# A change to a kernel

A Trainium2 kernel in raw Bass. Each change is traced through the code before it is run; then its result is given, and at the end why.

## The inputs

The reference program's inputs, by name, type and shape:

~~~text
L0_attn_x: float32 [16, 256, 128]
L0_attn_qkv_w: float32 [384, 128]
L0_attn_qkv_b: float32 [384]
L0_attn_out_w: float32 [128, 128]
L0_attn_out_b: float32 [128]
L0_ffn_W_in: float32 [128, 128]
L0_ffn_in_norm_w: float32 [128]
L0_ffn_Wr: float32 [8, 128]
L0_ffn_expert_bias: float32 [8]
L0_ffn_Wg: float32 [8, 512, 128]
L0_ffn_Wu: float32 [8, 512, 128]
L0_ffn_Wd: float32 [8, 128, 512]
L0_ffn_enorm_w: float32 [8, 128]
L0_ffn_out_norm_w: float32 [128]
L0_ffn_W_out: float32 [128, 128]
L0_c: float32 [16, 128]
L0_wmod: float32 [128, 768]
~~~

## The kernel

This version passes the check below. Parts that the changes do not touch are left out, as marked.

~~~python
from contextlib import ExitStack
import numpy as np
import concourse.bass as bass
from concourse import mybir
F32 = mybir.dt.float32
F16 = mybir.dt.float16
BF16 = mybir.dt.bfloat16
I32 = mybir.dt.int32
U32 = mybir.dt.uint32
ALU = mybir.AluOpType
ACT = mybir.ActivationFunctionType
AX = mybir.AxisListType
P = 128
B, L, D = 16, 256, 128
H, HD = 16, 8
NT = L // P
TOK = B * L
E, F, K = 8, 512, 2
FC = F // P
HE = HD + 1
STATE = HE * D
# ... lines 22 to 35 left out
YW = D + 1
HSCALE = 2.0 ** 11
SA, CA, GA, SB, CB, GB = range(6)
WN = 8
WC = 2 * E * F // WN
DN = 4
DC = E * FC * D // DN
C_ID, C_TRI, C_ONES, C_STRICT = 0, P, 2 * P, 3 * P
C_REG, C_IOTA = 4 * P, 4 * P + E
# ... lines 45 to 47 left out
C_SEL = C_T + TURNS * TURN
C_ONEB = C_SEL + 2 * P - H
C_END = C_ONEB + B
def shape_constants():
# ... lines 52 to 66 left out
    place = (token * K + np.arange(K)).reshape(P, -1).astype(np.uint32)
# ... lines 68 to 71 left out
W_IN = W_OUT + D
# ... lines 73 to 75 left out
W_BQ, W_INNORM, W_ONORM = (W_LAST + D + i for i in range(3))
W_END = W_ONORM + 1
def block_kernel(nc, x, c_wmod, weights_all, qkv_b, out_b, e_bias, wguT, wdT, e_norm, consts, place, filler, out):
    ctx = ExitStack()
    with ctx:
        def sb(name, shape, dt=F32):
            return ctx.enter_context(nc.sbuf_tensor(name, shape, dt))
        def sem(name):
            return ctx.enter_context(nc.semaphore(name))
# ... lines 85 to 92 left out
        cst = sb("cst", [P, C_END])
        place_sb = sb("place_sb", [P, B * NT * K], U32)
        ident, tri, ones, strict = (cst[:, c:c + P] for c in (C_ID, C_TRI, C_ONES, C_STRICT))
# ... lines 96 to 101 left out
        wqkv, wo, wr, w_in_rows, wout = (small[:, c:c + n] for c, n in (
            (W_QKV, 3 * D), (W_OUT, D), (W_R, E), (W_IN_ROWS, D), (W_LAST, D)))
        w_in = small[:, W_IN:W_IN + D + E]
        bq, innorm, onorm = (small[:, c:c + 1] for c in (W_BQ, W_INNORM, W_ONORM))
        bkv = sb("bkv", [3, 2 * D])
        bkv_part = sb("bkv_part", [3, 3, 2 * D], BF16)
        bkv3 = sb("bkv3", [3, 2 * D], BF16)
        bo = sb("bo", [P, D])
        bo_ga = sb("bo_ga", [B, D])
        bo_ga_part = sb("bo_ga_part", [B, 3, D], BF16)
        bo_ga3 = sb("bo_ga3", [96, D], BF16)
        oneb = sb("oneb", [96, B], BF16)
        wrn = sb("wrn", [P, E])
        ebias = sb("ebias", [P, E])
# ... lines 116 to 119 left out
        wd = sb("wd", [P, E * FC * D])
        wd_hi, wd_lo = (late[:, i * E * FC * D // 2:(i + 1) * E * FC * D // 2].bitcast(F16) for i in range(2))
        wd_junk = w_lo[:, 2 * E * F - DC:]
        wd_sq = sb("wd_sq", [P, DN])
# ... lines 124 to 128 left out
        woutn = sb("woutn", [P, D])
        mod_cols = sb("mod_cols", [P, 4 * B])
        gates_bc = sb("gates_bc", [P, B * 2 * D])
# ... lines 132 to 138 left out
        gate_row, clamp_a, clamp_s = (sb(n, [B, 2 * D]) for n in ("gate_row", "clamp_a", "clamp_s"))
        st = sb("st", [P, 2, NT, 6])
        mv = sb("mv", [P, 2, NT, 2])
        sd = sb("sd", [P, 2, NT])
        rs = sb("rs", [P, 2, NT])
        nmr = sb("nmr", [P, 2, NT])
# ... lines 145 to 151 left out
        prod = sb("prod", [P, NT, STATE])
# ... lines 153 to 171 left out
        oh_all = sb("oh_all", [P, B + 1, NT * K + 1, E], BF16)
        oh_lr = prod[:].rearrange("p t s -> p (t s)")[:, 8 * P:8 * P + B * NT * K * E].rearrange(
            "p (b t k e) -> p b t k e", t=NT, k=K, e=E)
        score = sb("score", [P, 2, NT, E])
        m8 = sb("m8", [P, 2, NT, 8])
        i8 = sb("i8", [P, 2, NT, 8], U32)
        region16 = sb("region16", [1, NT, E], BF16)
        ones16 = sb("ones16", [P, P], BF16)
# ... lines 180 to 185 stand in the diff
        wmaxs = sb("wmaxs", [P, WN])
        innorm_abs = sb("innorm_abs", [P, 1])
        w_by = sb("w_by", [P, 1])
        wmax = sb("wmax", [P, 1])
# ... lines 190 to 213 left out
        ident16 = sb("ident16", [P, P], F16)
# ... lines 215 to 230 left out
        bk = [ctx.enter_context(nc.psum_tensor(f"bank{i}", [P, 512], F32)) for i in range(8)]
        T, G, U, Y = bk[0:2], [b[:] for b in bk[2:4]], [b[:] for b in bk[4:6]], [b[:] for b in bk[6:8]]
        CUM = bk[0:3]
        TB, KV, ND, FFN, UB = bk[3:8]
        LOADS = [(0, 2), (2, 4), (4, 8), (8, B)]
        DEN = CUM[2][:, THIRD * P:THIRD * P + NT * 2 * H]
        RANK = FFN[:, L:L + NT * E]
        IOTA_PS, EBIAS_PS = (UB[:, NT * (D + E) + i * E:NT * (D + E) + (i + 1) * E] for i in range(2))
        UL = UB[:, 0:NT * (D + E)].rearrange("p (t d) -> p t d", t=NT)
        x_first, x_rest, c_ld, bkv_ld, w_ld, wgu_ld, moe_ld, filled = (
            sem(n) for n in ("x_first", "x_rest", "c_ld", "bkv_ld", "w_ld", "wgu_ld", "moe_ld", "filled"))
        eps_set = sem("eps_set")
        sc_done, modcol_ps, modcol_done = sem("sc_done"), sem("modcol_ps"), sem("modcol_done")
        gate_ps, clamped, gate_done, gates_out, gates_in = (
            sem(n) for n in ("gate_ps", "clamped", "gate_done", "gates_out", "gates_in"))
        bias_part = sem("bias_part")
        bo_part, bo_done = sem("bo_part"), sem("bo_done")
        w_small, router_ps, router_done = sem("w_small"), sem("router_ps"), sem("router_done")
        ln_mv, ln_sd, ln_rs, ln_nm, xn_done = (sem(n) for n in ("ln_mv", "ln_sd", "ln_rs", "ln_nm", "xn_done"))
        turn_ps, hT_done = sem("turn_ps"), sem("hT_done")
        kv_ps, q_ps, q_raw_done, k_raw_done, q_done, k_done = (
            sem(n) for n in ("kv_ps", "q_ps", "q_raw_done", "k_raw_done", "q_done", "k_done"))
        kv_done = [sem(f"kv_done_{t}") for t in range(NT)]
        cum_ps = [[sem(f"cum_ps_{t}_{c}") for c in range(3)] for t in range(NT)]
        cum_used = [[sem(f"cum_used_{t}_{c}") for c in range(3)] for t in range(NT)]
        s0_done, nd_ps, den_done, rden_done, rdenT_ps, rdenT_done = (
            sem(n) for n in ("s0_done", "nd_ps", "den_done", "rden_done", "rdenT_ps", "rdenT_done"))
        attnT_done, wo_done, x1_ps, x1_done = (sem(n) for n in ("attnT_done", "wo_done", "x1_ps", "x1_done"))
        ln2_mv, ln2_sd, ln2_rs, ln2_nm, xn2_done = (
            sem(n) for n in ("ln2_mv", "ln2_sd", "ln2_rs", "ln2_nm", "xn2_done"))
        h2T_done, u_ps, ssq_done, rms_done, rrs_done = (
            sem(n) for n in ("h2T_done", "u_ps", "ssq_done", "rms_done", "rrs_done"))
        hi_done, lo_done, rows_done = (sem(n) for n in ("hi_done", "lo_done", "rows_done"))
        ln_st, ln2_st = two("ln_st"), sem("ln2_st")
        scattered, yb_ld, stored = two("scattered"), [sem(f"yb_ld{i}") for i in range(4)], two("stored")
        lr_done, score_done, max_done, idx_done, oh_done = (
            sem(n) for n in ("lr_done", "score_done", "max_done", "idx_done", "oh_done"))
        count_done, rank_ps, ohs_done, pos_done = (
            sem(n) for n in ("count_done", "rank_ps", "ohs_done", "pos_done"))
        ph2, total_ps, tail_done, table_done, wmaxs_done, wmax_done, wscale_done, whi_done, wlo_done = (
            sem(n) for n in ("ph2", "total_ps", "tail_done", "table_done", "wmaxs_done", "wmax_done",
                             "wscale_done", "whi_done", "wlo_done"))
        wpow_done = sem("wpow_done")
        gate_diff, gate_sig = sem("gate_diff"), sem("gate_sig")
        wdsq_done, wsums_done, wnorm_ps, wnorm_done, wdby_done, wdhi_done, wdlo_done = (
            sem(n) for n in ("wdsq_done", "wsums_done", "wnorm_ps", "wnorm_done", "wdby_done", "wdhi_done", "wdlo_done"))
        slot_ld, y_scat, y_done = four("slot_ld"), four("y_scat"), four("y_done")
        guhi_done, gulo_done = sem("guhi_done"), sem("gulo_done")
        slotT_ps, hT3_done, g_ps, u3_ps, sg_done, gu_done, y_ps, ysq_done = (
            sem(n) for n in ("slotT_ps", "hT3_done", "g_ps", "u3_ps", "sg_done", "gu_done", "y_ps", "ysq_done"))
        rms4_done, rinv4_done, coef_done = sem("rms4_done"), sem("rinv4_done"), sem("coef_done")
        half_done, mix_done, mixT_ps, mixT_done = (sem(n) for n in ("half_done", "mix_done", "mixT_ps", "mixT_done"))
# ... lines 283 to 293 stand in the diff
            return oh_all[:, bass.ds(b, 1), 0:NT * K, :].rearrange("p o (t k) e -> p (o t) k e", k=K)
        def yb_of(b, t, k):
            return yb[:, bass.ds(b * NT + t, 1), k, 0:D].rearrange("p o d -> p (o d)")
        def again(n):
            return not (isinstance(n, int) and n <= 1)
        def batch_of_turn(i, j):
            return 4 * i + j, j % 2, 2 * i + j // 2 + 1
        def again_turn(i):
            return not (isinstance(i, int) and i == 0)
# ... lines 303 to 314 left out
        def _(sp):
            xv = x.rearrange("b (t p) d -> p (b t) d", p=P)
            xs = x_all[:].rearrange("p (n d) -> p n d", d=D)
            sp.dma_start(c_wmod_sb[:], c_wmod).then_inc(c_ld, 16)
            sp.dma_start(xs[:, 0:2 * NT, :], xv[:, 0:2 * NT, :]).then_inc(x_first, 16)
# ... lines 320 to 334 stand in the diff
            sp.wait_ge(tail_done, 1)
            tail_regs = [sp.alloc_register(f"tail{e}") for e in range(E // 2)]
            sp.load(tail_regs, tail[0:1, 0:E // 2])
            for e in range(E // 2):
                row = sp.snap(tail_regs[e], min_val=0, max_val=E * REGION - R)
                sp.dma_start(hbuf[bass.ds(row, R), :], filler[e * R:(e + 1) * R, :]).then_inc(filled, 16)
            sp.wait_ge(scattered[0], 16 * NT * K * (B // 2))
            sp.wait_ge(scattered[1], 16 * NT * K * (B // 2))
            sp.wait_ge(filled, 16 * (E + 1))
            sp.wait_ge(table_done, 1)
            row_regs = [sp.alloc_register(f"tile_row{s}") for s in range(TURN)]
            def load_tiles(i, tiles=TURN):
                sp.load(row_regs, tile_row[0:1, bass.ds(TURN * i, TURN)])
                for s in range(tiles):
                    row = sp.snap(row_regs[s], min_val=0, max_val=HROWS - R)
                    if again_turn(i):
                        sp.wait_ge(hT3_done, TURN * i + s - 3)
                    sp.dma_start(slots[:, s], hbuf[bass.ds(row, R), :].rearrange("(p j) w -> p j w", j=RB)).then_inc(
# ... lines 353 to 357 left out
            for s in range(TURN):
                sp.wait_ge(y_scat[s], 16 * RB * (TURNS if s < LAST else TURNS - 1))
# ... lines 360 to 362 left out
            def store(b, p):
                sp.wait_ge(ob_done, b + 1)
                sp.dma_start(out[bass.ds(b, 1), :, :].rearrange("o (t p) d -> p (o t) d", p=P),
                             ob[:, p]).then_inc(stored[p], 16)
            with sp.Fori(0, B // 2) as i:
                for p in range(2):
                    store(2 * i + p, p)
            for p in range(2):
                sp.wait_ge(stored[p], 16 * (B // 2))
        @block.gpsimd
        def _(pool):
            nc.gpsimd.memset(eps_ln[:], LN_EPS)
            nc.gpsimd.memset(eps_f[:], F_EPS)
# ... lines 376 to 388 stand in the diff
            pool.wait_ge(bias_part, 8)
# ... lines 390 to 403 stand in the diff
                if rte is not None:
                    pool.wait_ge(x1_done, rte[0] + 1)
                if qkv is not None:
                    b, p, n = qkv
                    pool.wait_ge(k_done, b + 1)
                    for t in range(NT):
                        kvt = kv[:, p, t, :].rearrange("p (e h d) -> p e h d", e=HE, d=HD)
                        k_in = kvt[:, HD:HE, :, :].to_broadcast([P, HD, H, HD])
# ... lines 412 to 422 stand in the diff
                        n = B // WO_CHUNKS
                        ga = gates_bc[:].rearrange("p (b g d) -> p b g d", g=2, d=D)[:, b * n:(b + 1) * n, 0, :]
                        nc.gpsimd.tensor_tensor(ga, ga, wo.unsqueeze(1).to_broadcast([P, n, D]),
                                                ALU.mult).then_inc(wo_done, 1)
                if rte is not None:
# ... lines 428 to 431 left out
                    nc.gpsimd.tensor_copy(rows[:, p, :, :, D:HW].rearrange("p t k o -> p (t k) o"),
                                          place_sb[:, bass.ds(b * NT * K, NT * K)].unsqueeze(2)).then_inc(rows_done, 1)
# ... lines 434 to 436 left out
                    for t in range(NT):
                        for k in range(K):
                            pool.indirect_dma_start(
# ... lines 440 to 445 stand in the diff
                for r in range(RB):
                    pool.indirect_dma_start(
                        ybuf, bass.IndirectOffsetOnAxis(ap=to_place[:, s, r:r + 1], axis=0),
# ... lines 449 to 454 left out
            def halve(b, p, n):
                if again(n):
                    pool.wait_ge(mix_done, b - 1)
                nc.gpsimd.tensor_tensor(half[:, p], yb[:, bass.ds(b * NT, NT), 0, 0:D],
                                        coef[:, bass.ds(b * NT, NT), 0:1].to_broadcast([P, NT, D]),
                                        ALU.mult).then_inc(half_done, 1)
            pool.wait_ge(coef_done, 1)
            for i in range(2):
                for j in range(4):
                    for g, (first, _) in enumerate(LOADS):
                        if first == 4 * i + j and g:
# ... lines 466 to 471 left out
        @block.scalar
        def _(act):
            act.wait_ge(c_ld, 16)
# ... lines 475 to 483 stand in the diff
                    last = nc.scalar.activation(xn_[:, p, t, :], x_all[:, bass.ds(b * L + t * P, P)], ACT.Identity,
                                                bias=nmr_[:, p, t:t + 1], scale=rs_[:, p, t:t + 1])
                last.then_inc(done, 1)
            def step(nrm, qkv, att, prj, inp, rte):
                if nrm is not None:
                    b, p, n = nrm
                    act.wait_ge(ln_mv, b + 1)
                    nc.scalar.activation(sd[:, p, :], mv[:, p, :, 1], ACT.Sqrt,
                                         bias=eps_ln[:]).then_inc(ln_sd, 1)
# ... lines 493 to 502 left out
                if qkv is not None:
                    b, p, n = qkv
                    if not again(n):
                        act.wait_ge(modcol_done, 1)
                    act.wait_ge(turn_ps, b + 1)
                    nc.scalar.activation(hT[:, p, :], TB[:, L:2 * L], ACT.Identity,
                                         bias=mod_cols[:, bass.ds(b, 1)],
                                         scale=mod_cols[:, bass.ds(B + b, 1)]).then_inc(hT_done, 1)
                if inp is not None:
                    b, p, n = inp
                    act.wait_ge(turn_ps, b + 4)
                    nc.scalar.activation(h2T[:, p, :], TB[:, 0:L], ACT.Identity,
                                         bias=mod_cols[:, bass.ds(2 * B + b, 1)],
                                         scale=mod_cols[:, bass.ds(3 * B + b, 1)]).then_inc(h2T_done, 1)
                if prj is not None:
# ... lines 518 to 521 left out
                    nc.scalar.activation(rdenT[:], ND[:, L:2 * L], ACT.Copy).then_inc(rdenT_done, 1)
# ... lines 523 to 533 left out
                if qkv is not None:
                    b, p, n = qkv
                    act.wait_ge(q_ps, b + 1)
                    if again(n):
                        act.wait_ge(nd_ps, b - 1)
                    nc.scalar.activation(q_raw[:], TB[:, 0:L], ACT.Relu, bias=bq).then_inc(q_raw_done, 1)
                    act.wait_ge(q_raw_done, b + 1)
# ... lines 541 to 546 stand in the diff
                    nc.scalar.activation(w_hi[:, w], wgu[:, w], ACT.Copy, scale=w_by[:]).then_inc(whi_done, 1)
# ... lines 548 to 559 stand in the diff
                    nc.scalar.activation(wnorm[:, 1:2], KV[:, 1:2], ACT.Sqrt).then_inc(wnorm_done, 1)
                if prj is not None:
                    b, p, n = prj
                    act.wait_ge(ln2_mv, b + 1)
                    nc.scalar.activation(sd2[:, p, :], mv2[:, p, :, 1], ACT.Sqrt,
                                         bias=eps_ln[:]).then_inc(ln2_sd, 1)
                if inp is not None:
                    b, p, n = inp
                    act.wait_ge(u_ps, b + 1)
                    for t in range(NT):
                        last = nc.scalar.activation(junk[:], UL[:, t, 0:D], ACT.Square,
                                                    accum_out=ssq[:, p, t:t + 1])
                        last.then_inc(ssq_done, 1)
                        act.wait_ge(ssq_done, NT * b + t + 1)
                    nc.scalar.activation(rms[:, p, :], ssq[:, p, :], ACT.Sqrt, bias=eps_rms_h[:],
                                         scale=1.0 / D / HSCALE ** 2).then_inc(rms_done, 1)
# ... lines 576 to 579 left out
            def projection_high(c):
                if c == 0:
                    act.wait_ge(wdby_done, 1)
                nc.scalar.activation(wd_hi[:, c * DC:(c + 1) * DC], wd[:, c * DC:(c + 1) * DC], ACT.Copy,
                                     scale=wd_by[:]).then_inc(wdhi_done, 1)
# ... lines 585 to 595 left out
            nc.scalar.activation(gate_all[:, :, 1], ldiff[:], ACT.Sigmoid, scale=-1.0).then_inc(gate_sig, 1)
            def gate(t, s, i, h):
# ... lines 598 to 600 left out
                nc.scalar.activation(sg[:, h, :], G[h], ACT.Silu, scale=descale[:]).then_inc(sg_done, 1)
            def high_part(t, s, i, h):
# ... lines 603 to 605 left out
                nc.scalar.activation(gu_hi[:, s % 2, h, :], gu[:, h, :], ACT.Copy).then_inc(guhi_done, 1)
            def square(t, s, i):
                act.wait_ge(y_ps, t + 1)
                for r in range(RB):
                    if not (isinstance(t, int) and t == 0 and r == 0):
                        act.wait_ge(ysq_done, RB * t + r)
                    nc.scalar.activation(junk3[:], Y[s % 2][:, r * D:(r + 1) * D], ACT.Square, scale=ydesc[:],
                                         accum_out=yt[:, s, r, D:YW]).then_inc(ysq_done, 1)
# ... lines 614 to 629 left out
            def rms_of_rows(g):
                act.wait_ge(yb_ld[g], 16)
                w = slice(LOADS[g][0] * NT, LOADS[g][1] * NT)
                nc.scalar.activation(rms4[:, w], yb[:, w, :, D], ACT.Sqrt, bias=eps_rms[:],
                                     scale=1.0 / D).then_inc(rms4_done, 1)
            def norm_out(b, p, n):
# ... lines 636 to 638 left out
                for t in range(NT):
                    nc.scalar.activation(junk[:], mix[:, p, t, :], ACT.Square,
                                         accum_out=ssq4[:, p, t:t + 1]).then_inc(ssq4_done, 1)
# ... lines 642 to 645 left out
                nc.scalar.activation(mixT[:, p, :], bk[p][:, 0:L], ACT.Copy).then_inc(mixT_done, 1)
                nc.scalar.activation(rms5[:, p, :], ssq4[:, p, :], ACT.Sqrt, bias=eps_rms[:],
                                     scale=1.0 / D).then_inc(rms5_done, 1)
# ... lines 649 to 651 left out
                if b in (0, 2, 5):
                    rms_of_rows((0, 2, 5).index(b) + 1)
            with act.Fori(2, B // 4) as i:
                for j in range(4):
# ... lines 656 to 690 stand in the diff
                for t in range(NT):
                    last = nc.vector.bn_stats(st_[:, p, t, :], x_all[:, bass.ds(b * L + t * P, P)])
                last.then_inc(st_done, 1)
            def norm_mean(st_, mv_, st_done, st_count, mv_done, p):
                alone()
                dve.wait_ge(st_done, st_count)
                for t in range(NT):
                    last = nc.vector.bn_aggr(mv_[:, p, t, :], st_[:, p, t, :])
                last.then_inc(mv_done, 1)
            def norm_inv(b, sd_, rs_, sd_done, rs_done, p):
                dve.wait_ge(sd_done, b + 1)
                nc.vector.reciprocal(rs_[:, p, :], sd_[:, p, :]).then_inc(rs_done, 1)
            def norm_shift(b, mv_, rs_, nmr_, rs_done, nm_done, p):
                dve.wait_ge(rs_done, b + 1)
                for t in range(NT):
# ... lines 706 to 711 stand in the diff
                    dve.wait_ge(q_done, b + 1)
                for cc in range(3):
                    dve.wait_ge(cum_ps[t][cc], b + 1)
                    if cc == 0 and t == 0 and (again(n) or p == 1):
                        dve.wait_ge(nd_ps, b)
                    cum = CUM[cc][:, 0:THIRD * P].rearrange("p (e i) -> p e i", i=P)
                    if t == 0:
                        nc.vector.tensor_tensor(s0[:, cc * THIRD:(cc + 1) * THIRD, :],
                                                cum[:, :, P - 1:P].to_broadcast([P, THIRD, H]),
                                                blk.unsqueeze(1).to_broadcast([P, THIRD, H]),
                                                ALU.mult).then_inc(s0_done, 1)
                    nc.vector.tensor_tensor(
                        prod[:, t, cc * THIRD * P:(cc + 1) * THIRD * P].rearrange("p (e i) -> p e i", i=P), cum,
                        qT[:, p, t * P:(t + 1) * P].unsqueeze(1).to_broadcast([P, THIRD, P]),
                        ALU.mult).then_inc(cum_used[t][cc], 1)
            def logits(b, p):
                dve.wait_ge(hi_done, b + 1)
                nc.vector.tensor_tensor(lr_all[:, bass.ds(b * NT, NT)], UL[:, :, D:D + E],
                                        rrs[:, p, :].unsqueeze(2).to_broadcast([P, NT, E]),
                                        ALU.mult).then_inc(lr_done, 1)
            def scores(b, p):
                dve.wait_ge(lr_done, b + 1)
                nc.vector.tensor_tensor(score[:, p], lr_all[:, bass.ds(b * NT, NT)],
                                        EBIAS_PS.unsqueeze(1).to_broadcast([P, NT, E]),
                                        ALU.add).then_inc(score_done, 1)
# ... lines 737 to 786 left out
            def projection_weights(s):
                if s == B:
                    dve.wait_ge(wdsq_done, DN)
                    nc.vector.tensor_reduce(wsums[:, 1:2], wd_sq[:], AX.X, ALU.add).then_inc(wsums_done, 1)
                elif s == NORM_STEP:
# ... lines 792 to 798 left out
                    nc.vector.tensor_scalar(wd_by[:], dinv[:], 2.0 ** 14, None, ALU.mult).then_inc(wdby_done, 1)
            def weights(s):
                if isinstance(s, int) and s in MAX_STEPS:
# ... lines 802 to 807 left out
                    if s == MAX_STEPS[-1]:
                        dve.wait_ge(wmaxs_done, WN)
                        then(nc.vector.tensor_reduce(wmax[:], wmaxs[:], AX.X, ALU.max))
                        nc.vector.tensor_tensor(wmax[:], wmax[:], innorm_abs[:], ALU.mult).then_inc(wmax_done, 1)
                        dve.wait_ge(wmax_done, 1)
                        nc.vector.tensor_tensor(wsums[:, 0:1], wmax[:], wmax[:], ALU.mult).then_inc(wsums_done, 1)
                elif not isinstance(s, int):
                    dve.wait_ge(whi_done, s - SCALE_STEP)
                    w = bass.ds(s * WC - (SCALE_STEP + 1) * WC, WC)
                    nc.vector.scalar_tensor_tensor(w_lo[:, w], wgu[:, w], w_by[:], w_hi[:, w], ALU.mult,
                                                   ALU.subtract).then_inc(wlo_done, 1)
            def weight_power(att):
                dve.wait_ge(cum_ps[0][0], att[0] + 1)
# ... lines 821 to 824 left out
            def weight_scale(att):
                dve.wait_ge(cum_ps[1][0], att[0] + 1)
                then(nc.vector.tensor_copy(wpow[:], MAX_ALL))
                then(nc.vector.reciprocal(wscale[:], wpow[:]))
                then(nc.vector.tensor_scalar(descale[:], wpow[:], 2.0 ** -14 / HSCALE, None, ALU.mult))
                nc.vector.tensor_scalar(w_by[:], wscale[:], 2.0 ** 14, innorm, ALU.mult,
                                        ALU.mult).then_inc(wscale_done, 1)
            def step(nrm, _qkv, att, prj, inp, rte):
                nb, np_, nn = nrm or (None,) * 3
# ... lines 834 to 848 stand in the diff
                if prj is not None:
                    dve.wait_ge(den_done, jb + 1)
                    nc.vector.reciprocal(rden[:], den[:]).then_inc(rden_done, 1)
                scale = isinstance(nb, int) and nb == SCALE_STEP
                if att is not None:
                    if scale:
                        weight_power(att)
                    running_products(att, 0)
                if prj is not None:
# ... lines 858 to 860 left out
                    nc.vector.tensor_tensor(attnT[:, jp, :], ND[:, 0:L], rdenT[:], ALU.mult).then_inc(attnT_done, 1)
                if rte is not None:
                    logits(rb, rp)
# ... lines 864 to 874 stand in the diff
                if prj is not None:
                    dve.wait_ge(x1_ps, jb + 1)
                    xb = x_all[:, bass.ds(jb * L, L)]
                    nc.vector.tensor_tensor(xb, FFN[:, 0:L], xb, ALU.add).then_inc(x1_done, 1)
                    alone()
                    dve.wait_ge(x1_done, jb + 1)
                    norm_stats(jb, st2, ln2_st, jp)
                    norm_mean(st2, mv2, ln2_st, jb + 1, ln2_mv, jp)
                if att is not None:
                    if scale:
# ... lines 885 to 1042 left out
        def _(pe):
            mm = nc.tensor.matmul
            pe.wait_ge(sc_done, 1)
            for j, part in enumerate((SA, CA, SB, CB)):
                last = mm(UB[:, j * B:(j + 1) * B], wmod_sb[:, part * D:(part + 1) * D], sc[:], start=True, stop=True)
            last.then_inc(modcol_ps, 1)
# ... lines 1049 to 1056 stand in the diff
                return min(b, B) if isinstance(b, int) else b
            def running_state(att, t, scale):
                b, p, n = att
                if not scale:
                    pe.wait_ge(kv_done[t], b + 1)
                for cc in range(3):
                    if t:
                        pe.wait_ge(cum_used[t - 1][cc], b + 1)
                    elif not first(b):
                        pe.wait_ge(cum_used[NT - 1][cc], b)
                    elif cc == 0:
                        pe.wait_ge(gate_done, 1)
                    if scale and cc == 0:
                        if t == 0:
                            pe.wait_ge(wmax_done, 1)
                            mm(MAX_ROW, wmax[:], ident, start=True, stop=True)
                        else:
                            pe.wait_ge(wpow_done, 1)
                            mm(MAX_ALL, ones[0:1, :], wpow_row[:], start=True, stop=True)
                        pe.wait_ge(kv_done[t], b + 1)
                    if t == 0 and cc == 2 and not first(b):
                        pe.wait_ge(den_done, b)
                    for j in range(THIRD):
                        e = cc * THIRD + j
                        last = mm(CUM[cc][:, j * P:(j + 1) * P], kv[:, p, t, e * D:(e + 1) * D], tri,
                                  start=True, stop=True)
                    last.then_inc(cum_ps[t][cc], 1)
            def head_sums(att, t):
# ... lines 1085 to 1088 left out
                if t == 0:
                    if not first(b):
                        pe.wait_ge(attnT_done, b)
                    else:
                        pe.wait_ge(router_done, 1)
# ... lines 1094 to 1098 left out
                for r in range(2):
                    for c in range(4):
                        e = 2 * c + r
                        mm(num[32 * c:32 * c + 32], sel[r], prod[:, t, e * P:(e + 1) * P],
                           start=(t == 0 and r == 0), stop=(r == 1))
                if t == NT - 1:
                    twice = blk.unsqueeze(1).to_broadcast([P, 2, H])
                    den_of = DEN.rearrange("p (t c h) -> p t c h", t=NT, c=2)
                    mm(den_of[:, 0], prod[:, 0, HD * P:HE * P], twice, start=True, stop=True)
                    mm(den_of[:, 1], prod[:, 1, HD * P:HE * P], twice, start=True, stop=False)
                    mm(den_of[:, 1], q, s0[:, HD:HE, :].to_broadcast([P, 2, H]), start=False,
# ... lines 1110 to 1116 stand in the diff
                    pe.wait_ge(wsums_done, 2)
                    mm(KV[:, 0:2], ones, wsums[:], start=True, stop=True).then_inc(wnorm_ps, 1)
                if inp is not None:
                    b, p, n = inp
                    pe.wait_ge(xn2_done, b + 1)
                    pe.wait_ge(q_done, done_by(b + 3))
                    for t in range(NT):
                        last = nc.tensor.transpose(TB[:, t * P:(t + 1) * P], xn2[:, p, t, :], ident)
                if qkv is not None:
                    b, p, n = qkv
# ... lines 1127 to 1132 stand in the diff
                    last.then_inc(turn_ps, 1)
                if prj is not None:
                    pe.wait_ge(rden_done, prj[0] + 1)
                    for t in range(NT):
                        for c in range(4):
                            last = mm(ND[32 * c:32 * c + 32, L + t * P:L + (t + 1) * P], rden[:, t, :], ident,
                                      start=True, stop=True)
                    last.then_inc(rdenT_ps, 1)
                if qkv is not None:
# ... lines 1142 to 1154 stand in the diff
                    last.then_inc(kv_ps, 1)
                if qkv is not None:
                    b, p, n = qkv
# ... lines 1158 to 1163 stand in the diff
                    if first(b):
                        pe.wait_ge(bo_done, 3)
                    pe.wait_ge(wo_done, b // (B // WO_CHUNKS) + 1 if isinstance(b, int) else WO_CHUNKS)
                    if not first(b):
                        pe.wait_ge(x1_done, b)
                    if rte is not None and not first(rte[0]):
                        pe.wait_ge(ohs_done, rte[0])
                    mm(FFN[:, 0:L].rearrange("p (t d) -> p t d", t=NT), oneb[:, bass.ds(b, 1)].to_broadcast([96, P]),
                       bo_ga3[:].unsqueeze(1).to_broadcast([96, NT, D]), start=True, stop=False)
# ... lines 1173 to 1194 left out
                if inp is not None:
# ... lines 1196 to 1199 left out
                    else:
                        pe.wait_ge(modcol_done, 1)
# ... lines 1202 to 1309 left out
def kernel(L0_attn_x, L0_attn_qkv_w, L0_attn_qkv_b, L0_attn_out_w, L0_attn_out_b, L0_ffn_W_in, L0_ffn_in_norm_w,
# ... lines 1311 to 1318 left out
    consts, place, filler = shape_constants()
# ... lines 1320 to 1344 left out
~~~

## The check

Each version is built for the chip and then run in the instruction-level simulator with its race detector on. The run must end, and the outputs must be finite and agree with the reference within bounds. A version can fail by a data race, a semaphore race, a deadlock, NaN or inf, wrong values, a read of memory that it has not written, or a refusal by the build. The simulator fills memory that was never written with NaN and refuses most reads of bytes that still belong to an earlier tile. The race detector takes semaphore waits and drains, with what follows from them, as order. Queue order serves between TensorE's matmuls and transposes, except in the row-tile case below; on another engine it does not order a compute instruction's write after an earlier compute instruction's read, whatever the distance. It also counts as data races, when nothing orders them, two engines on one PSUM bank and 32-partition quadrant, reads included; two matmuls from different row tiles of one tiling mode into one bank and quadrant; and two Pool instructions in which different Q7 cores both read or both write the same 16 partitions, the cores being counted from each operand's start partition. A wait on an engine's compute instruction covers its earlier compute instructions. Most reads of SBUF or PSUM bytes last written under another tensor's name are refused, padding included.

## Change 1, to the kernel above

~~~diff
--- before.py
+++ after.py
@@ -180,6 +180,7 @@
         strict16 = sb("strict16", [P, P], BF16)
         ohs = sb("ohs", [P, 2, NT, K, E])
         pos = sb("pos", [P, 2, NT * K], U32)
+        bkv_rest = prod[0:3, 0, 0:2 * D]
         spare = prod[0:1].rearrange("o t s -> o (t s)")
         tcmp, tge, tgn = (spare[:, a:a + n * m].rearrange("o (n m) -> o n m", m=m) for a, n, m in (
             (0, E, TOK // R), (E * TOK // R, TURNS * TURN, E), (E * TOK // R + TURNS * TURN * E, TURNS * TURN, E)))
@@ -283,11 +284,12 @@
         ssq4_done, rms5_done, rinv5_done, wgb_done, o_ps, ob_done = (
             sem(n) for n in ("ssq4_done", "rms5_done", "rinv5_done", "wgb_done", "o_ps", "ob_done"))
         SCALE_STEP = B - WN - 1
+        X_MID = 6
         WO_CHUNKS = 4
-        MAX_STEPS = range(SCALE_STEP - 5, SCALE_STEP - 1)
+        MAX_STEPS = range(SCALE_STEP - 4, SCALE_STEP)
         MAX_ROW = CUM[0][0:1, THIRD * P:THIRD * P + P]
         MAX_ALL = CUM[0][:, THIRD * P:THIRD * P + 1]
-        SQUARE_STEPS = range(B - WN - 4, B - WN)
+        SQUARE_STEPS = range(B - WN - DN // 2, B - WN)
         NORM_STEP = B + 1
         block = ctx.enter_context(nc.Block())
         def one_hots(b):
@@ -320,15 +322,16 @@
             sp.dma_start(bkv[:], qkv_b[:, D:3 * D].to_broadcast([3, 2 * D])).then_inc(bkv_ld, 16)
             sp.dma_start(cst[:], consts).then_inc(w_ld, 16)
             sp.dma_start(small[:], weights_all).then_inc(w_ld, 16)
-            sp.dma_start(bo[:], out_b.to_broadcast([P, D])).then_inc(w_ld, 16)
-            sp.dma_start(ebias[:], e_bias.to_broadcast([P, E])).then_inc(w_ld, 16)
-            sp.dma_start(place_sb[:], place).then_inc(w_ld, 16)
-            sp.dma_start(xs[:, 2 * NT:, :], xv[:, 2 * NT:, :]).then_inc(x_rest, 16)
+            sp.dma_start(bo[:], out_b.to_broadcast([P, D])).then_inc(bkv_ld, 16)
+            sp.dma_start(xs[:, 2 * NT:X_MID * NT, :], xv[:, 2 * NT:X_MID * NT, :]).then_inc(x_first, 16)
+            sp.dma_start(ebias[:], e_bias.to_broadcast([P, E])).then_inc(x_rest, 16)
+            sp.dma_start(place_sb[:], place).then_inc(x_rest, 16)
             sp.wait_ge(gate_done, 1)
             sp.dma_start(gbuf.rearrange("o (b g) -> (o b) g", b=B), gate_row[:]).then_inc(gates_out, 16)
             sp.wait_ge(gates_out, 16)
             sp.dma_start(gates_bc[:], gbuf.to_broadcast([P, B * 2 * D])).then_inc(gates_in, 16)
             sp.dma_start(wgu, wguT).then_inc(wgu_ld, 16)
+            sp.dma_start(xs[:, X_MID * NT:, :], xv[:, X_MID * NT:, :]).then_inc(x_rest, 16)
             sp.dma_start(wd[:], wdT).then_inc(moe_ld, 16)
             sp.dma_start(enorm[:], e_norm.to_broadcast([P, E * D])).then_inc(moe_ld, 16)
             sp.dma_start(hbuf[E * REGION:HROWS, :], filler[E * R:, :]).then_inc(filled, 16)
@@ -376,13 +379,14 @@
             nc.gpsimd.memset(bo_ga3[:], 0.0)
             nc.gpsimd.memset(eps_rms_h[:], RMS_EPS / HSCALE ** 2)
             nc.gpsimd.memset(eps_rms[:], RMS_EPS).then_inc(eps_set, 1)
-            pool.wait_ge(bkv_ld, 16)
+            pool.wait_ge(bkv_ld, 32)
             for i in range(3):
-                nc.gpsimd.tensor_copy(bkv_part[:, i], bkv[:]).then_inc(bias_part, 1)
+                nc.gpsimd.tensor_copy(bkv_part[:, i], (bkv_rest if i else bkv[:])).then_inc(bias_part, 1)
                 pool.wait_ge(bias_part, 2 * i + 1)
-                nc.gpsimd.tensor_tensor(bkv[:], bkv[:], bkv_part[:, i], ALU.subtract).then_inc(bias_part, 1)
+                nc.gpsimd.tensor_tensor(bkv_rest, (bkv_rest if i else bkv[:]), bkv_part[:, i],
+                                        ALU.subtract).then_inc(bias_part, 1)
                 pool.wait_ge(bias_part, 2 * i + 2)
-            pool.wait_ge(w_ld, 16 * 5)
+            pool.wait_ge(w_ld, 32)
             for i in range(3):
                 nc.gpsimd.tensor_tensor(bkv_part[:, i], bkv_part[:, i], ident[0:3, i:i + 1].to_broadcast([3, 2 * D]),
                                         ALU.mult).then_inc(bias_part, 1)
@@ -390,14 +394,15 @@
             nc.gpsimd.tensor_tensor(bkv3[:], bkv_part[:, 0], bkv_part[:, 1], ALU.add).then_inc(bias_part, 1)
             pool.wait_ge(bias_part, 10)
             nc.gpsimd.tensor_tensor(bkv3[:], bkv3[:], bkv_part[:, 2], ALU.add).then_inc(bias_part, 1)
-            pool.wait_ge(gate_done, 1)
-            nc.gpsimd.tensor_tensor(bo_ga[:], bo[0:B, :], gate_row[:, 0:D], ALU.mult).then_inc(bo_part, 1)
-            for i in range(3):
-                pool.wait_ge(bo_part, 2 * i + 1)
-                nc.gpsimd.tensor_copy(bo_ga_part[:, i], bo_ga[:]).then_inc(bo_part, 1)
-                if i < 2:
-                    pool.wait_ge(bo_part, 2 * i + 2)
-                    nc.gpsimd.tensor_tensor(bo_ga[:], bo_ga[:], bo_ga_part[:, i], ALU.subtract).then_inc(bo_part, 1)
+            def out_bias_parts():
+                pool.wait_ge(gate_done, 1)
+                nc.gpsimd.tensor_tensor(bo_ga[:], bo[0:B, :], gate_row[:, 0:D], ALU.mult).then_inc(bo_part, 1)
+                for i in range(3):
+                    pool.wait_ge(bo_part, 2 * i + 1)
+                    nc.gpsimd.tensor_copy(bo_ga_part[:, i], bo_ga[:]).then_inc(bo_part, 1)
+                    if i < 2:
+                        pool.wait_ge(bo_part, 2 * i + 2)
+                        nc.gpsimd.tensor_tensor(bo_ga[:], bo_ga[:], bo_ga_part[:, i], ALU.subtract).then_inc(bo_part, 1)
             def alone():
                 pool.wait_ge(eps_set, 1)
             def step(nrm, qkv, _att, _prj, _inp, rte):
@@ -412,11 +417,8 @@
                         v_in = v[:, p, t, :].rearrange("p (h e) -> p e h", e=HD).unsqueeze(3)
                         nc.gpsimd.tensor_tensor(kvt[:, 0:HD, :, :], k_in, v_in.to_broadcast([P, HD, H, HD]),
                                                 ALU.mult).then_inc(kv_done[t], 1)
-                    if isinstance(b, int) and b == 1:
-                        pool.wait_ge(w_small, 2)
-                        gb = gates_bc[:].rearrange("p (b g d) -> p b g d", g=2, d=D)[:, :, 1, :]
-                        nc.gpsimd.tensor_tensor(gb, gb, woutn[:].unsqueeze(1).to_broadcast([P, B, D]),
-                                                ALU.mult).then_inc(wgb_done, 1)
+                    if isinstance(b, int) and b == 0:
+                        out_bias_parts()
                     if isinstance(b, int) and b < WO_CHUNKS:
                         if b == 0:
                             pool.wait_ge(gates_in, 16)
@@ -440,6 +442,10 @@
                                 hbuf, bass.IndirectOffsetOnAxis(ap=pos[:, p, t * K + k:t * K + k + 1], axis=0),
                                 rows[:, p, t, k, :], None).then_inc(scattered[p], 16)
             pipelined(pool, step)
+            pool.wait_ge(w_small, 2)
+            pool.wait_ge(wdlo_done, DN)
+            gb = gates_bc[:].rearrange("p (b g d) -> p b g d", g=2, d=D)[:, :, 1, :]
+            nc.gpsimd.tensor_tensor(gb, gb, woutn[:].unsqueeze(1).to_broadcast([P, B, D]), ALU.mult).then_inc(wgb_done, 1)
             def scatter_tile(s, n):
                 alone()
                 pool.wait_ge(y_done[s], n)
@@ -475,9 +481,6 @@
             nc.scalar.activation(sc[:], cT_sb, ACT.Silu).then_inc(sc_done, 1)
             act.wait_ge(eps_set, 1)
             nc.scalar.activation(junk[:, 0:1], eps_ln[:], ACT.Sqrt)
-            act.wait_ge(bo_part, 6)
-            for i in range(3):
-                nc.scalar.activation(bo_ga3[32 * i:32 * i + B, :], bo_ga_part[:, i], ACT.Copy).then_inc(bo_done, 1)
             def norm(b, p, rs_, nmr_, xn_, nm_done, done):
                 act.wait_ge(nm_done, b + 1)
                 for t in range(NT):
@@ -541,6 +544,11 @@
                     nc.scalar.activation(qT[:, p, :], q_raw[:], ACT.Identity, bias=eps_f[:]).then_inc(q_done, 1)
                 if nrm is not None:
                     norm(nrm[0], nrm[1], rs, nmr, xn, ln_nm, xn_done)
+                if qkv is not None and isinstance(qkv[0], int) and qkv[0] == 1:
+                    act.wait_ge(bo_part, 6)
+                    for i in range(3):
+                        nc.scalar.activation(bo_ga3[32 * i:32 * i + B, :], bo_ga_part[:, i],
+                                             ACT.Copy).then_inc(bo_done, 1)
                 if nrm is not None and not isinstance(nrm[0], int):
                     act.wait_ge(wscale_done, 1)
                     w = bass.ds(nrm[0] * WC - (SCALE_STEP + 1) * WC, WC)
@@ -548,12 +556,12 @@
                 s = nrm[0] if nrm is not None else qkv[0] + 1 if qkv is not None else att[0] + 2 if att is not None else (
                     prj[0] + 3 if prj is not None else inp[0] + 4 if inp is not None else rte[0] + 5)
                 if isinstance(s, int) and s in SQUARE_STEPS:
-                    c = s - SQUARE_STEPS[0]
-                    if c == 0:
+                    if s == SQUARE_STEPS[0]:
                         act.wait_ge(moe_ld, 32)
-                    nc.scalar.activation(wd_junk, wd[:, c * DC:(c + 1) * DC], ACT.Square,
-                                         accum_out=wd_sq[:, c:c + 1]).then_inc(wdsq_done, 1)
-                    act.wait_ge(wdsq_done, c + 1)
+                    for c in range(2 * (s - SQUARE_STEPS[0]), 2 * (s - SQUARE_STEPS[0]) + 2):
+                        nc.scalar.activation(wd_junk, wd[:, c * DC:(c + 1) * DC], ACT.Square,
+                                             accum_out=wd_sq[:, c:c + 1]).then_inc(wdsq_done, 1)
+                        act.wait_ge(wdsq_done, c + 1)
                 if isinstance(s, int) and s == NORM_STEP:
                     act.wait_ge(wnorm_ps, 1)
                     nc.scalar.activation(wnorm[:, 0:1], KV[:, 0:1], ACT.Copy)
@@ -656,35 +664,6 @@
                     norm_out(*batch_of_turn(i, j))
         @block.vector
         def _(dve):
-            dve.wait_ge(modcol_ps, 1)
-            mc = mod_cols[:].rearrange("p (g k b) -> p g k b", g=2, k=2)
-            mp = UB[:, 0:4 * B].rearrange("p (g k b) -> p g k b", g=2, k=2)
-            nc.vector.tensor_copy(mc[:, :, 0, :], mp[:, :, 0, :])
-            nc.vector.tensor_scalar(mc[:, :, 1, :], mp[:, :, 1, :], 1.0, None, ALU.add).then_inc(modcol_done, 1)
-            g = CUM[0][0:B, 0:2 * D]
-            dve.wait_ge(gate_ps, 1)
-            nc.vector.tensor_scalar(clamp_a[:], g, -1.0, 0.25, ALU.mult, ALU.max).then_inc(clamped, 1)
-            nc.vector.tensor_scalar(clamp_s[:], g, 0.0, 2.0, ALU.is_ge, ALU.mult).then_inc(clamped, 1)
-            dve.wait_ge(clamped, 2)
-            nc.vector.tensor_tensor(clamp_a[:], clamp_a[:], g, ALU.max).then_inc(clamped, 1)
-            dve.wait_ge(clamped, 3)
-            nc.vector.scalar_tensor_tensor(gate_row[:], clamp_s[:], -1.0, clamp_a[:],
-                                           ALU.add, ALU.mult).then_inc(gate_done, 1)
-            dve.wait_ge(w_ld, 16 * 5)
-            nc.vector.tensor_scalar(wrn[:], wr, innorm, None, ALU.mult).then_inc(w_small, 1)
-            nc.vector.tensor_scalar(woutn[:], wout, onorm, None, ALU.mult).then_inc(w_small, 1)
-            nc.vector.tensor_copy(ident16[:], ident)
-            nc.vector.tensor_scalar(innorm_abs[:], innorm, -1.0, innorm, ALU.mult, ALU.max)
-            nc.vector.memset(oh_all[:, 0, NT * K, :], 0.0)
-            nc.vector.tensor_copy(region16[:], cst[0:1, C_REG:C_REG + E].unsqueeze(1).to_broadcast([1, NT, E]))
-            dve.wait_ge(modcol_ps, 1)
-            nc.vector.tensor_copy(IOTA_PS, cst[:, C_IOTA:C_IOTA + E])
-            nc.vector.tensor_copy(EBIAS_PS, ebias[:])
-            nc.vector.tensor_copy(oneb[:], cst[0:96, C_ONEB:C_ONEB + B])
-            nc.vector.tensor_copy(ones16[:], ones)
-            nc.vector.tensor_copy(strict16[:], strict).then_inc(w_small, 1)
-            dve.wait_ge(router_ps, 1)
-            nc.vector.tensor_scalar(w_in[:, D:D + E], ND[:, 0:E], 1.0 / HSCALE, None, ALU.mult).then_inc(router_done, 1)
             def alone():
                 dve.wait_ge(w_small, 3)
             def norm_stats(b, st_, st_done, p):
@@ -706,6 +685,41 @@
                     last = nc.vector.tensor_scalar(nmr_[:, p, t:t + 1], mv_[:, p, t, 0:1], -1.0, rs_[:, p, t:t + 1],
                                                    ALU.mult, ALU.mult)
                 last.then_inc(nm_done, 1)
+            dve.wait_ge(x_first, 16)
+            for b in range(2):
+                norm_stats(b, st, ln_st[b], b)
+                dve.wait_ge(ln_st[b], 1)
+                for t in range(NT):
+                    last = nc.vector.bn_aggr(mv[:, b, t, :], st[:, b, t, :])
+                last.then_inc(ln_mv, 1)
+            norm_inv(0, sd, rs, ln_sd, ln_rs, 0)
+            norm_shift(0, mv, rs, nmr, ln_rs, ln_nm, 0)
+            dve.wait_ge(modcol_ps, 1)
+            mc = mod_cols[:].rearrange("p (g k b) -> p g k b", g=2, k=2)
+            mp = UB[:, 0:4 * B].rearrange("p (g k b) -> p g k b", g=2, k=2)
+            nc.vector.tensor_copy(mc[:, :, 0, :], mp[:, :, 0, :])
+            nc.vector.tensor_scalar(mc[:, :, 1, :], mp[:, :, 1, :], 1.0, None, ALU.add).then_inc(modcol_done, 1)
+            g = CUM[0][0:B, 0:2 * D]
+            dve.wait_ge(gate_ps, 1)
+            nc.vector.tensor_scalar(clamp_a[:], g, -1.0, 0.25, ALU.mult, ALU.max).then_inc(clamped, 1)
+            nc.vector.tensor_scalar(clamp_s[:], g, 0.0, 2.0, ALU.is_ge, ALU.mult).then_inc(clamped, 1)
+            dve.wait_ge(clamped, 2)
+            nc.vector.tensor_tensor(clamp_a[:], clamp_a[:], g, ALU.max).then_inc(clamped, 1)
+            dve.wait_ge(clamped, 3)
+            nc.vector.scalar_tensor_tensor(gate_row[:], clamp_s[:], -1.0, clamp_a[:],
+                                           ALU.add, ALU.mult).then_inc(gate_done, 1)
+            dve.wait_ge(w_ld, 32)
+            nc.vector.tensor_scalar(wrn[:], wr, innorm, None, ALU.mult).then_inc(w_small, 1)
+            nc.vector.tensor_scalar(woutn[:], wout, onorm, None, ALU.mult).then_inc(w_small, 1)
+            nc.vector.tensor_copy(ident16[:], ident)
+            nc.vector.tensor_scalar(innorm_abs[:], innorm, -1.0, innorm, ALU.mult, ALU.max)
+            nc.vector.memset(oh_all[:, 0, NT * K, :], 0.0)
+            nc.vector.tensor_copy(region16[:], cst[0:1, C_REG:C_REG + E].unsqueeze(1).to_broadcast([1, NT, E]))
+            dve.wait_ge(modcol_ps, 1)
+            nc.vector.tensor_copy(IOTA_PS, cst[:, C_IOTA:C_IOTA + E])
+            nc.vector.tensor_copy(oneb[:], cst[0:96, C_ONEB:C_ONEB + B])
+            nc.vector.tensor_copy(ones16[:], ones)
+            nc.vector.tensor_copy(strict16[:], strict).then_inc(w_small, 1)
             def running_products(att, t):
                 b, p, n = att
                 if t == 0:
@@ -834,15 +848,23 @@
                 jb, jp, _jn = prj or (None,) * 3
                 rb, rp, rn = rte or (None,) * 3
                 if nrm is not None:
-                    if isinstance(nb, int):
-                        dve.wait_ge(x_first if nb < 2 else x_rest, 16)
-                    norm_stats(nb, st, ln_st[np_], np_)
+                    if isinstance(nb, int) and nb >= 2:
+                        dve.wait_ge(x_first if nb < X_MID else x_rest, 32 if nb < X_MID else 48)
+                    if not isinstance(nb, int) or nb >= 2:
+                        norm_stats(nb, st, ln_st[np_], np_)
                 if prj is not None:
                     dve.wait_ge(nd_ps, jb + 1)
                     nc.vector.tensor_scalar(den[:], DEN.rearrange("p (t h) -> p t h", t=NT), F_EPS, None,
                                             ALU.max).then_inc(den_done, 1)
-                if nrm is not None:
+                if nrm is not None and (not isinstance(nb, int) or nb >= 2):
                     norm_mean(st, mv, ln_st[np_], nn, ln_mv, np_)
+                if isinstance(nb, int) and nb == 2:
+                    dve.wait_ge(router_ps, 1)
+                    nc.vector.tensor_scalar(w_in[:, D:D + E], ND[:, 0:E], 1.0 / HSCALE, None,
+                                            ALU.mult).then_inc(router_done, 1)
+                if isinstance(nb, int) and nb == 4:
+                    dve.wait_ge(x_rest, 48)
+                    nc.vector.tensor_copy(EBIAS_PS, ebias[:])
                 if rte is not None:
                     dve.wait_ge(rms_done, rb + 1)
                     nc.vector.reciprocal(rrs[:, rp, :], rms[:, rp, :]).then_inc(rrs_done, 1)
@@ -864,11 +886,11 @@
                     scores(rb, rp)
                     low_halves(rb, rp)
                     best(rb, rp)
-                if nrm is not None:
+                if nrm is not None and not (isinstance(nb, int) and nb == 0):
                     norm_inv(nb, sd, rs, ln_sd, ln_rs, np_)
                 if rte is not None:
                     best_index(rb, rp)
-                if nrm is not None:
+                if nrm is not None and not (isinstance(nb, int) and nb == 0):
                     norm_shift(nb, mv, rs, nmr, ln_rs, ln_nm, np_)
                 if rte is not None:
                     one_hot(rb, rp)
@@ -1049,8 +1071,6 @@
             wv = wmod_sb.rearrange("p (g k d) -> p g k d", g=2, k=3)[:, :, 2, :]
             mm(CUM[0][0:B, 0:2 * D].rearrange("p (g d) -> p g d", g=2), sc[:], wv, start=True,
                stop=True).then_inc(gate_ps, 1)
-            pe.wait_ge(w_small, 1)
-            mm(ND[:, 0:E], w_in_rows, wrn[:], start=True, stop=True).then_inc(router_ps, 1)
             def first(b):
                 return isinstance(b, int) and b == 0
             def done_by(b):
@@ -1110,7 +1130,8 @@
                        stop=True).then_inc(nd_ps, 1)
             def step(nrm, qkv, att, prj, inp, rte):
                 scale = nrm is not None and isinstance(nrm[0], int) and nrm[0] == SCALE_STEP
-                if att is not None:
+                filling = att is not None and first(att[0])
+                if att is not None and not filling:
                     running_state(att, 0, scale)
                 if inp is not None and isinstance(inp[0], int) and inp[0] == NORM_STEP - 4:
                     pe.wait_ge(k_done, B)
@@ -1127,6 +1148,8 @@
                     pe.wait_ge(xn_done, b + 1)
                     if not first(b):
                         pe.wait_ge(q_done, b)
+                    else:
+                        pe.wait_ge(w_ld, 32)
                     for t in range(NT):
                         last = nc.tensor.transpose(TB[:, L + t * P:L + (t + 1) * P], xn[:, p, t, :], ident)
                 if inp is not None or qkv is not None:
@@ -1142,13 +1165,16 @@
                     b, p, n = qkv
                     pe.wait_ge(hT_done, b + 1)
                     if first(b):
-                        pe.wait_ge(w_ld, 16 * 5)
-                        pe.wait_ge(bias_part, 11)
-                        pe.wait_ge(w_small, 3)
+                        pe.wait_ge(bkv_ld, 32)
+                        for t in range(NT):
+                            mm(KV[:, t * 2 * D:(t + 1) * 2 * D], ones[0:1, :], bkv[0:1, :], start=(t == 0), stop=False)
                     else:
+                        if isinstance(b, int) and b == 1:
+                            pe.wait_ge(bias_part, 11)
+                            pe.wait_ge(w_small, 3)
                         pe.wait_ge(k_done, b)
-                    mm(KV[:].rearrange("p (t n) -> p t n", t=NT), ones16[0:3, :],
-                       bkv3[:].unsqueeze(1).to_broadcast([3, NT, 2 * D]), start=True, stop=False)
+                        mm(KV[:].rearrange("p (t n) -> p t n", t=NT), ones16[0:3, :],
+                           bkv3[:].unsqueeze(1).to_broadcast([3, NT, 2 * D]), start=True, stop=False)
                     for t in range(NT):
                         last = mm(KV[:, t * 2 * D:(t + 1) * 2 * D], hT[:, p, t * P:(t + 1) * P], wqkv[:, D:3 * D],
                                   start=False, stop=(t == NT - 1))
@@ -1158,6 +1184,11 @@
                     if inp is not None:
                         pe.wait_ge(h2T_done, inp[0] + 1)
                     mm(TB[:, 0:L], wqkv[:, 0:D], hT[:, p, :], start=True, stop=True).then_inc(q_ps, 1)
+                    if first(b):
+                        pe.wait_ge(w_small, 1)
+                        mm(ND[:, 0:E], w_in_rows, wrn[:], start=True, stop=True).then_inc(router_ps, 1)
+                if filling:
+                    running_state(att, 0, scale)
                 if prj is not None:
                     b, p, n = prj
                     pe.wait_ge(attnT_done, b + 1)
~~~

### Trace

1. The diff, hunk by hunk.
- `bkv_rest`: a new view of `prod`, partitions 0-2, first 256 columns.
- `X_MID = 6`; `MAX_STEPS` goes from 2..5 to 3..6; `SQUARE_STEPS` from 4..7 to 6..7.
- SP queue: `bo` counts on `bkv_ld`; x batches 2..5 count on `x_first`; `ebias`, `place_sb` and the rest of x count on `x_rest`.
- Pool: the bias split works in `bkv_rest`; `out_bias_parts` moves to `b == 0`; the `wgb_done` product moves after the pipeline.
- ACT: the `bo_ga3` copies move to qkv batch 1; there are two squares per step.
- DVE: norms 0 and 1 move ahead of the preamble; the router scale moves to step 2 and the `EBIAS_PS` copy to step 4.
- PE: the router matmul moves into qkv 0; the batch 0 bias is a fp32 matmul; `running_state` of batch 0 comes later.

2. `bkv_rest` shares bytes with `prod`. Can DVE's first `prod` write meet Pool's split? DVE writes after `cum_ps[0][0]` reaches 1. PE issues that matmul after `kv_done[0]` reaches 1, and Pool signals `kv_done` after its preamble. The split waits on `bias_part` between its instructions, and `bkv_rest` is always read under the name `prod`. Closed by `pe.wait_ge(kv_done[t], b + 1)`.

3. Batch 0 bias: `mm(KV[:, ...], ones[0:1, :], bkv[0:1, :], start=(t == 0), stop=False)`. At t=0 the start clears the bits of the whole bank, as the Trainium skill's PSUM page states. At t=1 columns 256..511 find clear bits and overwrite. The later matmuls have start=False and add. `bkv` is no longer overwritten by Pool, and `bkv_ld` 32 covers both of its DMAs. `ones` is covered by PE's `w_ld` 32 before the transposes. The values are right.

4. Router: PE writes ND in step 1 after `w_small` 1. DVE reads it at `nb == 2` after `router_ps`, and `head_sums` for batch 0 waits `router_done`. DVE reaches its `w_small` after `gate_done`, which PE's preamble feeds. PE's step 1 needs `hT_done` 1, which needs `modcol_done`, from earlier DVE work, and `xn_done` 1, which ACT signals after DVE's earlier `ln_nm` 1. There is no cycle.

5. DVE preamble: `ln_mv` reaches 2, then `norm_inv(0)` waits `ln_sd` 1. ACT gives that in its step 0 after `ln_mv` 1. ACT no longer waits `bo_part` 6 first, which would have closed a cycle through `gate_done`. In step 1 the guards skip stats and mean, and `norm_inv(1)` runs on `ln_sd` 2. Step 2 reuses `st[:, 0]` and waits `ln_st[0]` 2, matching n=2. The reads of `mv[:, 0]` by `norm_shift(0)` are behind `ln_nm` 1, `norm(0)` and `ln_sd` 2, so they are ordered before the rewrite.

6. `EBIAS_PS` is in UB, bank 7. Can the copy at step 4 meet PE's first U matmul, also of step 4? PE waits `rden_done` 2 in step 4 before its inp part. DVE issues that reciprocal in step 4 after the copy, and a wait on an engine's compute instruction covers its earlier compute ones. Closed by `pe.wait_ge(rden_done, prj[0] + 1)`.

7. `place_sb`: Pool lost its 80-count wait. Its first read is in step 5 (rte 0). Before it comes `k_done` 5, which follows from `kv_ps` 5, `hT_done` 5, `xn_done` 5 and `ln_nm` 5. DVE signals `ln_nm` 5 in step 4, after `dve.wait_ge(x_rest, 48)`. Covered. `x_rest` is waited on only at 48, the sum of its three DMAs.

8. `bo_ga3`: `bo_part` counts 1 + 3 + 2 = 6 in Pool's step 1. ACT copies in step 2, and PE waits `bo_done` 3 in step 3. Closed. The squares run c = 0, 1 at s=6 and 2, 3 at s=7, so all four slices are done. `wd_junk` lies in `w_lo`, and DVE's first write there waits `whi_done` 1, which ACT signals after the squares. `wmax_done` comes at step 6, before PE's use at step 7. The `wgb_done` product waits `wdlo_done`; the lines that signal it are left out, so nothing is charged there.

9. `x_first` now has two DMAs. SP issues
`sp.dma_start(xs[:, 0:2 * NT, :], ...).then_inc(x_first, 16)`
and, after `bkv`, `cst`, `small` and `bo`,
`sp.dma_start(xs[:, 2 * NT:X_MID * NT, :], ...).then_inc(x_first, 16)`.
DVE waits `dve.wait_ge(x_first, 16)` in the preamble and 32 for batches 2..5. Does anything hold the second DMA until the first has landed? The first SP wait printed after them is `sp.wait_ge(gate_done, 1)`, and it comes after both. So both can be in flight with one semaphore.

10. What can meet the wait for 16? The Trainium skill's DMA page says that each SDMA engine a DMA uses raises the semaphore by one as its own share lands, that completion is not FIFO per issuing engine, and that two DMAs in flight on one semaphore can fill an earlier count. With 128 partitions each DMA posts 16 single increments. Ten from the first and six from the second give 16 while six engines of the first have not landed. `bn_stats` of batch 0 would then read part of `x_all` before it is written. The intermediate threshold of 16 can therefore be met by different increments.

11. Do the other shared semaphores have the same shape? `w_ld` is waited on only at 32, `bkv_ld` only at 32, `x_rest` only at 48 and `moe_ld` only at 32, each the full total. Before the change `x_first` had one DMA and a wait of 16, also its total. Only the new `x_first` 16 is a partial total with a later DMA already issued.

12. Forecast. The steps on PSUM, `prod` and the moved copies close. The remaining fault is the wait for 16 on `x_first`: nothing orders the second DMA's increments after that wait. It stands at the first DVE instruction and is a property of the program, not of one timing. The detector is expected to report it as a semaphore race, ahead of any data race that follows from it. The doubt is whether the simulator treats two DMAs on one queue as completing in order.

Verdict before the run: it fails with a semaphore race (chance of passing: 20 in 100).

### Result

The version failed with a semaphore race.

~~~text
SemaphoreRace: DVE (I-1723) waits for semaphore $100 x_first >= 16, which can be met by SP (I-53) (incremented it to 16) and also by SP (I-58) (incremented it to 32): on hardware the wait may pass after either.
~~~

## Trying a fix

Steps 9 to 11 found this fault: DVE's `x_first` >= 16 can be met by I-53 or I-58, both in flight. The repair tried here keeps I-58 off that semaphore; `x_rest`, waited on only at its full 48, can carry it once the late x DMA changes places.

~~~diff
--- before.py
+++ after.py
@@ -324,5 +324,5 @@
             sp.dma_start(small[:], weights_all).then_inc(w_ld, 16)
             sp.dma_start(bo[:], out_b.to_broadcast([P, D])).then_inc(bkv_ld, 16)
-            sp.dma_start(xs[:, 2 * NT:X_MID * NT, :], xv[:, 2 * NT:X_MID * NT, :]).then_inc(x_first, 16)
+            sp.dma_start(xs[:, 2 * NT:X_MID * NT, :], xv[:, 2 * NT:X_MID * NT, :]).then_inc(x_rest, 16)
             sp.dma_start(ebias[:], e_bias.to_broadcast([P, E])).then_inc(x_rest, 16)
             sp.dma_start(place_sb[:], place).then_inc(x_rest, 16)
@@ -332,5 +332,5 @@
             sp.dma_start(gates_bc[:], gbuf.to_broadcast([P, B * 2 * D])).then_inc(gates_in, 16)
             sp.dma_start(wgu, wguT).then_inc(wgu_ld, 16)
-            sp.dma_start(xs[:, X_MID * NT:, :], xv[:, X_MID * NT:, :]).then_inc(x_rest, 16)
+            sp.dma_start(xs[:, X_MID * NT:, :], xv[:, X_MID * NT:, :]).then_inc(x_first, 16)
             sp.dma_start(wd[:], wdT).then_inc(moe_ld, 16)
             sp.dma_start(enorm[:], e_norm.to_broadcast([P, E * D])).then_inc(moe_ld, 16)
@@ -850,5 +850,5 @@
                 if nrm is not None:
                     if isinstance(nb, int) and nb >= 2:
-                        dve.wait_ge(x_first if nb < X_MID else x_rest, 32 if nb < X_MID else 48)
+                        dve.wait_ge(x_rest if nb < X_MID else x_first, 48 if nb < X_MID else 32)
                     if not isinstance(nb, int) or nb >= 2:
                         norm_stats(nb, st, ln_st[np_], np_)
~~~

The second increment of `x_first` now comes from a DMA behind SP's wait for `gate_done`, which DVE signals after its wait for 16, so it is ordered after that wait. Batches 2 to 5, `ebias` and `place_sb` share `x_rest`, total 48; later batches wait for `x_first` 32. No semaphore is added. `place_sb` stays covered through the earlier wait for 48. The remaining risk is a second fault in the moved norms, router or bias work, hidden by the first. Chance of passing: 80 in 100.

The patched version passed the check.

The run confirms that the patched version passes the check; it was not run on a chip. The patch cures the fault and adds no semaphore. DVE's statistics of batches 2 to 5 now also wait for `ebias` and `place_sb`, which share `x_rest`. The `EBIAS_PS` copy at step 4 no longer waits for the late x DMA. The three hunks were tested only together.

## Why change 1 failed

A wait for part of the total of a semaphore that only DMAs raise is safe only if each increment it does not count is ordered after the wait, or after the increments it counted. The Trainium skill's DMA page gives the ground: engines of one DMA post their increments separately. Before the change, `x_first` had one DMA and a wait for its full count.

A run on a chip could go wrong too: the skill page reports stale reads on trn2 from this pattern, and `bn_stats` could read rows not yet landed. This kernel was not run on a chip.

The trace in hindsight. Steps 9 and 10 decided it, and they hold: one semaphore, two unfenced DMAs, a wait for half the total. Step 11's full totals (32, 32, 48, 32) match the printed waits. Step 6's place of the U matmul, step 7's link from `kv_ps` to `k_done` and step 8's `wgb_done` remark rest on left-out lines. The result settles step 12's doubt: the checker does not treat two DMAs issued by SP as completing in order. The patched version keeps the rest of the change, and the check found no other fault in it.

To carry over. When a change puts a second DMA on a semaphore, look for a wait below the new total where the second DMA is ordered neither after the wait nor after the increments that the wait counts; give each DMA in flight its own semaphore, wait for the full sum, or issue the second DMA only after that wait has passed or after the first DMA's full count has arrived.
